# A change to a kernel

A Trainium2 kernel in raw Bass. Each change is traced through the code before it is run; then its result is given, and at the end why.

## The inputs

The reference program's inputs, by name, type and shape:

~~~text
L0_attn_in_features: float32 [32, 256, 128]
L0_attn_Wq: float32 [128, 128]
L0_attn_Wk: float32 [128, 128]
L0_attn_Wv: float32 [128, 128]
L0_attn_Wo: float32 [128, 128]
L0_ffn_integration_weight: float32 [128]
L0_ffn_mu: float32 [128]
L0_ffn_router_w1: float32 [128, 32]
L0_ffn_router_b1: float32 [32]
L0_ffn_router_w2: float32 [32, 8]
L0_ffn_router_b2: float32 [8]
L0_ffn_halt_w1: float32 [128, 32]
L0_ffn_halt_b1: float32 [32]
L0_ffn_halt_w2: float32 [32, 1]
L0_ffn_halt_b2: float32 [1]
L0_ffn_expert_w1: float32 [8, 256, 64]
L0_ffn_expert_b1: float32 [8, 64]
L0_ffn_expert_w2: float32 [8, 64, 384]
L0_ffn_expert_b2: float32 [8, 384]
L0_ffn_shared_w1: float32 [256, 64]
L0_ffn_shared_b1: float32 [64]
L0_ffn_shared_w2: float32 [64, 384]
L0_ffn_shared_b2: float32 [384]
L0_ffn_shared_weight: float32 []
L0_ffn_refine_w1: float32 [128, 256]
L0_ffn_refine_b1: float32 [256]
L0_ffn_refine_w2: float32 [256, 128]
L0_ffn_refine_b2: float32 [128]
L1_attn_time_maa_x: float32 [1, 1, 128]
L1_attn_time_maa_rg: float32 [1, 1, 128]
L1_attn_time_maa_wa: float32 [1, 1, 128]
L1_attn_time_maa_k: float32 [1, 1, 128]
L1_attn_time_maa_v: float32 [1, 1, 128]
L1_attn_time_maa_w1: float32 [128, 128]
L1_attn_time_maa_w2: float32 [4, 32, 128]
L1_attn_time_decay: float32 [1, 1, 128]
L1_attn_time_decay_w1: float32 [128, 64]
L1_attn_time_decay_w2: float32 [64, 128]
L1_attn_time_faaaa: float32 [1, 1, 2, 64]
L1_attn_time_aaaaa: float32 [1, 1, 128]
L1_attn_time_aaa_w1: float32 [128, 16]
L1_attn_time_aaa_w2: float32 [16, 128]
L1_attn_time_kkk_w1: float32 [128, 16]
L1_attn_time_kkk_w2: float32 [16, 128]
L1_attn_gate_w1: float32 [128, 128]
L1_attn_gate_w2: float32 [128, 128]
L1_attn_ma_w1: float32 [128, 16]
L1_attn_ma_w2: float32 [16, 128]
L1_attn_time_misc_a: float32 [1, 1, 128]
L1_attn_mk_w1: float32 [128, 16]
L1_attn_mk_w2: float32 [16, 128]
L1_attn_time_misc_k: float32 [1, 1, 128]
L1_attn_w_receptance: float32 [128, 128]
L1_attn_w_key: float32 [128, 128]
L1_attn_w_value: float32 [128, 128]
L1_attn_w_output: float32 [128, 128]
L1_attn_ln_w: float32 [128]
L1_attn_ln_b: float32 [128]
L1_ffn_conf_w: float32 [8, 128]
L1_ffn_conf_b: float32 [8]
L1_ffn_gate_w: float32 [8, 512, 128]
L1_ffn_up_w: float32 [8, 512, 128]
L1_ffn_down_w: float32 [8, 128, 512]
L1_ffn_wealth: float32 [8]
~~~

## The kernel

This version passes the check below. Parts that the changes do not touch are left out, as marked.

~~~python
from contextlib import ExitStack
from itertools import islice
import numpy as np
import concourse.bass as bass
from concourse import mybir
F32 = mybir.dt.float32
F32R = mybir.dt.float32r
BF16 = mybir.dt.bfloat16
U32 = mybir.dt.uint32
ALU = mybir.AluOpType
ACT = mybir.ActivationFunctionType
AX = mybir.AxisListType
# ... lines 13 to 27 left out
        self.e, self.at = e, {}
    def wait_ge(self, signal=None, *event):
        if signal is not None and not isinstance(self.e, Counting):
            n = signal.count[event]
            if n > self.at.get(signal.sem.name, 0):
                self.e.wait_ge(signal.sem, n)
                self.at[signal.sem.name] = n
class Counting:
    def then_inc(self, *a):
        return self
# ... lines 38 to 46 left out
        self.ids, self.n, self.at, self.before, self.given = list(ids), 0, {}, {}, {}
        self.held = {}
    def take(self, *use):
        i = self.ids[self.n % len(self.ids)]
        self.n += 1
        self.at[use], self.before[use] = i, self.held.get(i)
        self.held[i] = use
        return i
    def give(self, use, signal, *event):
        self.given[use] = (signal, *event)
    def free(self, *use):
        old = self.before[use]
        return self.given.get(old, ()) if old is not None else ()
# ... lines 60 to 65 left out
        self.ps = ctx.enter_context(nc.psum_tensor("ps", [128, 8, 512], F32))[:, :, :]
# ... lines 67 to 91 left out
        out, at = {}, 0
# ... lines 93 to 137 left out
def stage_a(c):
    ps, xT = c.ps, c.xT
# ... lines 140 to 160 left out
    zero = c.new_signal("a_zero")
# ... lines 162 to 167 left out
    misc = c.banks([4, 5])
# ... lines 169 to 180 left out
    def pool(pool):
        pool.e.memset(va, 0.0).then_inc(*zero("va"))
        pool.e.memset(nm, 0.0).then_inc(*zero("nm"))
# ... lines 184 to 297 left out
    def act(act):
# ... lines 299 to 306 left out
        def prep(u, s):
# ... lines 308 to 337 left out
            elif s == 11:
                k = misc.at.get(("wv", u), 0)
                act.wait_ge(feat, u, "wv")
                act.wait_ge(zero, "va")
# ... lines 342 to 361 left out
    def dve(dve):
# ... lines 363 to 414 left out
        def nm_split(b, h):
# ... lines 416 to 424 left out
            dve.wait_ge(zero, "nm")
# ... lines 426 to 465 left out
    p.update(wq=by_head(x["L0_attn_Wq"].T), wk=by_head(x["L0_attn_Wk"].T), wv=x["L0_attn_Wv"].T, wo=wo,
             ones=np.tile(np.kron(np.eye(4, dtype=np.float32), np.ones((1, 8), np.float32)).reshape(1, 128), (128, 1)))
    return stack(p, LAYOUT["A"])
PAIRS, SUBS, MACROS, ROW_B = 28, 92, 23, 131
# ... lines 470 to 480 left out
def top_two(dve, done, sc, desc, r, tmp, wide=(128, 64, 8)):
# ... lines 482 to 484 left out
    dbc = desc.rearrange("p (a e) -> p a e", a=1).broadcast_to(wide)
    def one(i, src, mx, oh):
        at = tmp[:, :, 2 + 4 * i:3 + 4 * i]
        dve.e.tensor_reduce(mx, src, AX.X, ALU.max).then_inc(*done(i, "max"))
        dve.wait_ge(done, i, "max")
        dve.e.tensor_tensor(cand, src, mx.broadcast_to(wide), ALU.is_equal).then_inc(*done(i, "eq"))
# ... lines 491 to 495 left out
        dve.e.tensor_tensor(oh, cand, at.broadcast_to(wide), ALU.is_equal).then_inc(*done(i, "hot"))
# ... lines 497 to 504 left out
def two_weights(dve, done, exped, r, tmp, event=("exp",)):
# ... lines 506 to 513 left out
        self.c, self.w, self.xc, self.sq, self.misc, self.out = c, w, xc, sq, misc, out
# ... lines 515 to 571 left out
def stage_b(c):
    ps, xT = c.ps, c.xT
# ... lines 574 to 585 left out
    hr = sb1([128, 2, 512])
# ... lines 587 to 600 left out
    x0, x1, v1, x2 = sb([128, 3, 512]), sb([128, 2, 512]), sb([128, 2, 512]), sb([128, 3, 512])
# ... lines 602 to 604 left out
    GP, L, G, U = sb([128, 2, 3, 512]), sb([128, 3, 512]), sb([128, 3, 512]), sb([128, 3, 512])
# ... lines 606 to 613 left out
    misc = c.banks([6, 7])
# ... lines 615 to 636 left out
    pairs = c.aps["wP"]
# ... lines 638 to 644 left out
    def sp(sp):
        sp.wait_ge(c.ended, "A")
        sp.wait_ge(tabled, "table")
        def weights(i):
# ... lines 649 to 651 left out
            for s in range(4):
                n = 4 * i + s
                own = sp.e.value_load(table[0:1, 1, n:n + 1], min_val=0, max_val=(PAIRS - 1) * 128)
                sp.e.dma_start(pw[:, i % HELD, s, :], pairs[bass.ds(own, 128), :]).then_inc(
# ... lines 656 to 659 left out
        for i in range(MACROS):
# ... lines 661 to 673 left out
            sp.e.dma_start(part, empty[:, 0:lot * ROW].rearrange("p (a k) -> p a k", a=1).broadcast_to(list(part.shape))
# ... lines 675 to 686 left out
    def pe(pe):
# ... lines 688 to 702 left out
        def score(bt):
# ... lines 704 to 708 left out
            for j in range(4):
                m = pe.e.matmul(own[:, :, j, :], hr[:, z, sub(j)], w["rw2"], start=False, stop=True,
# ... lines 711 to 734 left out
        def bring(i, _):
# ... lines 736 to 741 left out
            for n in range(2):
                k = misc.take("cb", i, n)
                pe.wait_ge(*misc.free("cb", i, n))
                for s in range(4):
                    m = pe.e.matmul(ps[:, k, sub(s)], xin[:, i % X_DEEP, s, 129 + n:130 + n].broadcast_to([128, 128]),
                                    w["ident"], start=(s == 0), stop=True, skip_group_check=True)
                m.then_inc(*cb_pe(i, n))
        def hidden(i, it):
            xi, wi = tile(x0, i) if it == 0 else x1[:, i % 2, :], pw[:, i % HELD, :, :]
# ... lines 751 to 826 left out
    def act(act):
# ... lines 828 to 837 left out
        def feel(bt):
# ... lines 839 to 842 left out
            act.e.activation(hr[:, bt % 2, :], ps[:, hidden_r.at.get((bt,), 0), :], ACT.Gelu,
# ... lines 844 to 882 left out
        def centre(i, it):
# ... lines 884 to 891 left out
            act.e.activation(xm[:, it, :], x1[:, i % 2, :] if it else tile(x0, i), ACT.Identity,
# ... lines 893 to 895 left out
        def soft(i, it):
            k, to = trio.at.get(("three", i, it, 1), 0), L if it else GP[:, 1, :, :]
# ... lines 898 to 927 left out
    def dve(dve):
# ... lines 929 to 934 left out
        dve.e.tensor_tensor(rf2.rearrange("p (m n) -> p m n", m=2), w["rf2"].rearrange("p (m n) -> p m n", m=2),
                            w["iw"].rearrange("p (m n) -> p m n", m=1).broadcast_to([128, 2, 128]), ALU.mult)
# ... lines 937 to 945 left out
        def choose(bt):
# ... lines 947 to 957 left out
            for e in range(7):
                m = dve.e.tensor_tensor(many[:, at:at + 7 - e, :], sel[:, e + 1:8, :],
                                        sel[:, e:e + 1, :].broadcast_to([128, 7 - e, 16]), ALU.mult)
# ... lines 961 to 968 left out
            if bt:
                dve.wait_ge(ranked, bt, "own")
                dve.e.tensor_tensor(prior, prior, run.rearrange("p (g j) -> p g j", j=1).broadcast_to([128, PAIRS, 16]),
# ... lines 972 to 976 left out
        def place(bt):
# ... lines 978 to 981 left out
            dve.e.tensor_tensor(upto, ps[:, k, 0:448].rearrange("p (g j) -> p g j", j=16),
                                w["base"].rearrange("p (g j) -> p g j", j=1).broadcast_to([128, PAIRS, 16]),
# ... lines 984 to 1027 left out
        by_sub = lambda v, n: v.rearrange("p (i a) -> p i a", a=1).broadcast_to([128, SUBS, n])
        by_key = lambda v, n: v.rearrange("p (a g) -> p a g", a=1).broadcast_to([128, SUBS, n])
        six, begun = (past[:, 0, :, 0:6], past[:, 0, :, 8:14]), tb[:, 5, :]
# ... lines 1031 to 1037 left out
        dve.e.tensor_reduce(begun, past[:, 1, :, :], AX.X, ALU.add).then_inc(*tabled("begun"))
        dve.wait_ge(tabled, "begun")
        dve.e.scalar_tensor_tensor(out=begun, in0=begun, scalar=-128.0, in1=w["count128"], op0=ALU.mult,
                                   op1=ALU.add).then_inc(*tabled("within"))
        dve.wait_ge(tabled, "within")
        dve.e.scalar_tensor_tensor(out=begun, in0=owner, scalar=float(AREA), in1=begun, op0=ALU.mult,
# ... lines 1044 to 1064 left out
        dve.e.tensor_copy(table[:, 0, :], begun)
        dve.e.tensor_copy(table[:, 1, :], tb[:, 4, :]).then_inc(*tabled("table"))
        dve.wait_ge(scattered)
        def bring(i, _):
# ... lines 1069 to 1073 left out
            dve.e.tensor_copy(tile(x0, i), ps[:, k, :]).then_inc(*x_dve(i))
# ... lines 1075 to 1081 left out
        def soft(i, it):
            k, to = trio.at.get(("three", i, it, 1), 0), L if it else GP[:, 1, :, :]
# ... lines 1084 to 1088 left out
            if it:
                dve.wait_ge(halt, i, it, "xm")
                dve.e.tensor_tensor(L, L, xm[:, 1:2, :].broadcast_to(one3), ALU.mult).then_inc(*upd(i, 1, "xm"))
# ... lines 1092 to 1094 left out
        def gates(i, it):
            if it == 0:
# ... lines 1097 to 1113 left out
                dve.e.tensor_tensor(GP[:, :, 0, :], GP[:, :, 0, :],
                                    hx.rearrange("p (a n) -> p a n", a=1).broadcast_to(two),
# ... lines 1116 to 1120 left out
                dve.e.scalar_tensor_tensor(out=x1[:, i % 2, :], in0=GP[:, 0, 0, :], scalar=-0.025, in1=tile(x0, i),
# ... lines 1122 to 1125 left out
            vb = vh.rearrange("p (a n) -> p a n", a=1).broadcast_to(one3)
# ... lines 1127 to 1132 left out
            dve.e.tensor_tensor(L, U, L, ALU.subtract).then_inc(*upd(i, 1, "next"))
            dve.wait_ge(upd, i, 1, "next")
            dve.e.tensor_tensor(L[:, 1:3, :], L[:, 1:3, :], cb[:, i % 3, :, :], ALU.mult).then_inc(*upd(i, 1, "c"))
            dve.wait_ge(gate, i, 1, 2)
            dve.wait_ge(upd, i, 1, "c")
            dve.e.scalar_tensor_tensor(out=G, in0=G, scalar=1.0, in1=L, op0=ALU.add,
# ... lines 1139 to 1174 left out
    def pool(pool):
        pool.wait_ge(c.ended, "A")
        pool.e.memset(empty, 0.0).then_inc(*blank("zero"))
        pool.wait_ge(blank, "zero")
# ... lines 1179 to 1190 left out
        pool.e.memset(hs[96:128, :, :], 0.0).then_inc(*ones("zero"))
        pool.wait_ge(ones, "zero")
        pool.e.memset(hs[96:97, :, :], 1.0).then_inc(*ones("h"))
        pool.wait_ge(ones, "h")
        def bring(i, _):
            if i >= 3:
                pool.wait_ge(three_s, i - 3, 1, 2)
            pool.e.tensor_copy(hots[:, i % 3, :].rearrange("p (s n) -> p s n", n=128),
                               hot[:, 4 * i:4 * i + 4].rearrange("p (s n) -> p s n", n=1)
                               .broadcast_to([128, 4, 128])).then_inc(*x_pool(i, "hot"))
# ... lines 1201 to 1203 left out
            pool.e.tensor_tensor(own, own, fixed.rearrange("p (s n) -> p s n", s=1).broadcast_to([128, 4, 128]),
# ... lines 1205 to 1217 left out
def pack_b(x):
# ... lines 1219 to 1225 left out
    p.update(rw1=np.concatenate([np.concatenate([z(128, 32 * q), f("router_w1"), z(128, 96 - 32 * q)], 1)
                                  for q in range(4)], 1), rb1=col(np.tile(f("router_b1"), 4)), rw2=np.concatenate([np.concatenate([z(32, 8 * q), f("router_w2"), z(32, 24 - 8 * q)], 1) for q in range(4)], 0),
             rb2=np.concatenate([np.tile(f("router_b2"), 16)[None], z(127, 128)], 0), desc=rows(np.arange(8, 0, -1)))
# ... lines 1229 to 1236 left out
    p["hw2"] = np.concatenate([z(64, 128), np.broadcast_to(f("halt_w2"), (32, 128)), z(32, 128)], 0)
    p["hb2"] = np.broadcast_to(f("halt_b2"), (128, 1))
    p["sw"] = np.broadcast_to(f("shared_weight"), (128, 1))
# ... lines 1240 to 1252 left out
    f = lambda n: x["L0_ffn_" + n]
    w1, b1, w2 = f("expert_w1"), f("expert_b1"), f("expert_w2")
    out = []
    for a in range(8):
        for b in range(a + 1, 8):
            out.append(np.concatenate([w1[a][0:128], w1[b][0:128], w1[a][128:256], w1[b][128:256],
                                       np.concatenate([w2[a], w2[b]], 0),
                                       np.concatenate([b1[a], b1[b]]).reshape(128, 1)], 1))
    return np.ascontiguousarray(np.concatenate(out, 0))
LAYOUT["C"] = [("mean", 128, 128), ("ident", 128, 128), ("eps", 128, 1), ("one", 128, 1), ("bones", 128, 128), ("bmean", 128, 128),
               ("masks", 128, 5 * 32), ("imask", 128, 32), ("reset", 128, 512),
               ("mw1", 128, 128), ("mw2", 128, 512), ("maa", 128, 5), ("td", 128, 1), ("fa", 128, 1),
               ("ab", 128, 3), ("wr", 128, 128), ("wk", 128, 128), ("wv", 128, 128), ("wo", 128, 128),
               ("gw1", 128, 128), ("gw2", 128, 128), ("waw1", 128, 128), ("kw1", 128, 128),
               ("waw2", 128, 384), ("kw2", 128, 256), ("lnw", 128, 1), ("lnb", 128, 1), ("gneps", 128, 1),
               ("k10ln2", 128, 1),
               ("cw", 128, 8), ("cbias", 128, 32), ("ones", 128, 128), ("wealth", 128, 8), ("desc", 128, 8),
# ... lines 1270 to 1278 stand in the diff
             "L": [(u, half) for u in range(16) for half in range(2)][1:],
             "S": [(u,) for u in range(16)]}
    at = {name: 0 for name in lanes}
    pace = {name: 0.0 for name in lanes}
    begun = {k: 0 for k in range(-4, 64)}
    done = {("E", 0), ("L", 0, 0)}
    def ready(name):
        if not lanes[name]:
            return False
        u = lanes[name][0][0]
        if name == "E":
# ... lines 1290 to 1296 stand in the diff
        at[name] += 1
        if name == "S" and at[name] == WRITTEN:
            done.add(("x", *lanes[name][0]))
        if at[name] == STEPS[name]:
            done.add((name, *lanes[name].pop(0)))
            at[name] = 0
        return step
    for n in range(STEPS["E"]):
        yield "E", 0, n
    for n in range(STEPS["L"]):
        yield "L", 0, 0, n
    active, k = [], 0
    while k < 64 or active:
        if k < 64 and (not active or (len(active) == 1 and begun[active[0]] >= HALFWAY)):
            while ("L", k // 4, k % 4 // 2) not in done:
                for name in ("L", "E", "S"):
                    if ready(name):
# ... lines 1314 to 1317 left out
        for a in list(active):
            yield "I", a, begun[a]
            begun[a] += 1
            if begun[a] == STEPS["I"]:
                active.remove(a)
            for name in lanes:
                pace[name] = min(pace[name] + PACE[name], 1.0 + PACE[name])
# ... lines 1325 to 1327 left out
    while lanes["S"]:
        yield advance("S")
def by(v, n):
    return v.rearrange("p (b n) -> p b n", n=n)
def stage_c(c):
    ps, xT = c.ps, c.xT
# ... lines 1334 to 1344 left out
    G = sb([128, 3, 16])
    Sx = sb([128, 3, 2, 64])
    LB = sb([128, 4, 2, 512])
    AR = sb([128, 5, 4, 2, 64])
    aR, rT = sb([128, 512]), sb([128, 2, 512])
    aT, bH, kH = (sb([128, 512]) for _ in range(3))
    MT = sb([128, 2, 2, 4, 32])
    TM = sb([128, 2, 4, 128])
    R = sb([128, 2, 2, 128])
    X1, AV, TT = sb([128, 2, 2, 32]), sb([128, 2, 2, 64]), sb([128, 2, 2, 32])
    Z = sb([128, 2, 2, 2, 3, 32])
# ... lines 1356 to 1365 left out
    tb = by(spare[:, 16 * TILES:19 * TILES], TILES)
    te = by(spare[:, 19 * TILES:19 * TILES + 16], 8)
    heads = (slice(0, 64), slice(64, 128))
    pairs, misc = c.banks([0, 2]), c.banks([4, 5, 6, 7])
    zero, hb_s = c.new_signal("c_zero"), c.new_signal("c_half_bias")
    e_pe, e_act, e_dve, e_pool = (c.new_signal(f"c_feat_{n}") for n in ("pe", "act", "dve", "pool"))
    l_act, l_dve, l_pool = (c.new_signal(f"c_level_{n}") for n in ("act", "dve", "pool"))
    i_pe, i_act, i_dve = (c.new_signal(f"c_chunk_{n}") for n in ("pe", "act", "dve"))
# ... lines 1374 to 1377 left out
    def levels_free(e, u, half):
        if u:
            e.wait_ge(i_pe, 4 * (u - 1) + 2 * half + 1, "tp")
    def levels_ready(e, u, half):
        e.wait_ge(e_dve, u, "G")
        e.wait_ge(l_act, u, half, "end")
        e.wait_ge(l_dve, u, half, "end")
        e.wait_ge(l_pool, u, half, "kh")
        e.wait_ge(l_pool, u, half, "e2", 3)
# ... lines 1387 to 1399 left out
    def pe(pe):
        pe.wait_ge(c.ended, "B")
        pe.wait_ge(c.loaded_c)
        def hold(k, n):
            pe.e.matmul(ps[:, k, 0:n], w["bones"], w["reset"][:, 0:n], start=True, stop=True, skip_group_check=True)
# ... lines 1405 to 1408 left out
        def feat(u, s):
# ... lines 1410 to 1435 left out
            elif s == 13:
                pe.wait_ge(e_act, u, "9a")
                pe.wait_ge(e_act, u, "9b")
                pe.wait_ge(zero, "c")
                one(u, "kk", w["kw2"][:, 0:128], P[9])
                one(u, "s0", w["waw2"][:, 128:256], P[8])
                one(u, "s1", w["waw2"][:, 256:384], P[8])
                one(u, "s2", w["kw2"][:, 128:256], P[9])
            elif s == 14:
                one(u, "dw", w["waw2"][:, 0:128], P[8])
            elif s == 19:
                pe.wait_ge(e_act, u, "kk2")
                one(u, "n", w["bones"], P[3])
        def chunk(k, s):
            u, tile, y = k // 4, k % 4, k % 2
            z, cols = u % 3, slice(k % 4 * 128, k % 4 * 128 + 128)
            mtv, quads = MT[:, y, :, :, :], [slice(32 * i, 32 * i + 32) for i in range(4)]
# ... lines 1453 to 1463 stand in the diff
                            ts = slice(tile * 128 + 32 * i, tile * 128 + 32 * i + 32)
                            for h, hr in enumerate(heads):
                                lhs = LB[hr, li, j, ts] if li < 4 else (bR2[hr, u % 2, ts] if j == 0 else kB[hr, z, ts])
                                if li < 5:
                                    m = pe.e.matmul(by(ps[q, b + h, at:at + 32], 16), lhs,
                                                    AR[hr, li, tile, :, 16 * i:16 * i + 16], start=(li == 0 and j == 0),
                                                    stop=True, skip_group_check=True)
# ... lines 1471 to 1488 stand in the diff
                for h, q in own:
                    m = pe.e.matmul(ps[q, b, h * 64 + 32:h * 64 + 64], mtv[q, h, 0, :], X1[q, y, h, :], start=False,
                                    stop=True, skip_group_check=True)
                m.then_inc(*i_pe(k, "z", 1))
                b = misc.take("av", k)
                pe.wait_ge(i_act, k, "tm")
                pe.wait_ge(*misc.free("av", k))
                for h, q in own:
# ... lines 1497 to 1509 stand in the diff
                    pe.e.matmul(new[q, h, lo:2, :], old[q, h, 2, :], old[q, h, lo:2, :], start=(h == 0), stop=False,
                                skip_group_check=True)
                for h, q in own:
                    pe.e.matmul(new[q, h, 2, :], old[q, h, 0, :], old[q, h, 2, :], start=False, stop=True,
                                skip_group_check=True)
                for h, q in own:
# ... lines 1516 to 1525 stand in the diff
                for h, q in own:
# ... lines 1527 to 1537 stand in the diff
                for h, q in own:
# ... lines 1539 to 1545 stand in the diff
                pe.wait_ge(*pairs.free("bd", k, 1))
                hold(b, 256)
                pe.wait_ge(i_act, k, "ap")
                pe.wait_ge(i_dve, k, "lev", 5)
                block = [(ch, h, quads[ch]) for ch in range(4) for h in range(2)]
                for ch, h, tr in block:
                    pe.e.matmul(ps[heads[h], ch, 0:64], R[tr, y, h, 0:64], TM[tr, y, 2, heads[h]], start=True,
                                stop=True, skip_group_check=True)
                for ch, h, tr in block:
                    pe.e.matmul(ps[heads[h], ch, 128:160], R[tr, y, h, 0:64], mtv[tr, h, 1, :], start=False, stop=True,
                                skip_group_check=True)
                for ch, h, tr in block:
                    pe.e.matmul(ps[heads[h], ch, 64:128], TM[tr, y, 2, heads[h]], R[tr, y, h, 64:128],
                                start=False, stop=False, skip_group_check=True)
                for ch, h, tr in block:
                    pe.e.matmul(ps[heads[h], ch, 64:128], TM[tr, y, 3, heads[h]], TM[tr, y, 1, heads[h]],
                                start=False, stop=True, skip_group_check=True)
                for ch, h, tr in block:
                    pe.e.matmul(ps[heads[h], ch, 160:192], TM[tr, y, 1, heads[h]], mtv[tr, h, 3, :], start=False,
                                stop=False, skip_group_check=True)
                for ch, h, tr in block:
                    m = pe.e.matmul(ps[heads[h], ch, 160:192], R[tr, y, h, 64:128], mtv[tr, h, 1, :], start=False,
                                    stop=True, skip_group_check=True)
                m.then_inc(*i_pe(k, "bd"))
        def state(u, s):
            z, s = u % 2, s - 1
            if 0 <= s <= 6:
                ck = s + 1
                cur = Sx[:, s % 3, :, :]
                if ck < 7:
                    k = misc.take("s", u, ck)
                    pe.wait_ge(*misc.free("s", u, ck))
                    hold(k, 256)
                pe.wait_ge(s_dve, u, "S", s)
                if ck < 7:
                    pe.wait_ge(i_act, 4 * u + 3, "bd")
                    for b in range(2):
                        for hr in heads:
                            m = pe.e.matmul(ps[hr, k, b * 64:b * 64 + 64], BN[hr, z, ck, b, 0:64], cur[hr, b, :],
# ... lines 1585 to 1596 left out
            elif s == 8:
                k = misc.take("fc", u)
                pe.wait_ge(*misc.free("fc", u))
                hold(k, 256)
# ... lines 1601 to 1628 left out
            elif s == 18:
                k = misc.take("rl", u)
                pe.wait_ge(*misc.free("rl", u))
                hold(k, 256)
# ... lines 1633 to 1643 left out
            elif s == 22:
                k = misc.take("rk", u)
                pe.wait_ge(*misc.free("rk", u))
                hold(k, 256)
# ... lines 1648 to 1652 left out
        for step in steps_c():
            if step[0] == "E":
                feat(*step[1:])
            elif step[0] == "I":
                chunk(*step[1:])
            elif step[0] == "S":
# ... lines 1659 to 1663 left out
    def act(act):
# ... lines 1665 to 1673 left out
        def feat(u, s):
# ... lines 1675 to 1715 left out
            elif s == 12:
                tbl(EXP_TANH)
                act.wait_ge(e_pe, u, "xk")
                act.wait_ge(zero, "ranks")
# ... lines 1720 to 1757 left out
        def level(u, half, s):
            z, hc = u % 2, slice(half * 256, half * 256 + 256)
            if s == 1:
                act.wait_ge(l_dve, u, half, "E")
                act.e.activation(toend, toend, ACT.Exp).then_inc(*l_act(u, half, "E"))
            elif 3 <= s <= 14 and s % 3 == 1:
                li = (s - 3) // 3
                act.wait_ge(l_dve, u, half, "d", li)
                act.e.activation(Dm[:, li % 2, :], Dm[:, li % 2, :], ACT.Exp).then_inc(*l_act(u, half, "f", li))
            elif s == 16:
                tl = slice(2 * half, 2 * half + 2)
                aRight = aR[:, hc].rearrange("p (b k n) -> p b k n", k=2, n=1)[:, :, 1, :]
                act.wait_ge(e_dve, u, "a")
                levels_free(act, u, half)
                act.e.activation(AR[:, 4, tl, 0, :].rearrange("p t (b n) -> p t b n", n=1),
                                 aRight.rearrange("p (t b) n -> p t b n", t=2),
                                 ACT.Copy).then_inc(*l_act(u, half, "end"))
# ... lines 1775 to 1788 stand in the diff
                                 ACT.Copy).then_inc(*i_act(k, "z", 1))
                misc.give(("z", k, 1), i_act, k, "z", 1)
                b = misc.at.get(("av", k), 0)
# ... lines 1792 to 1816 stand in the diff
                act.e.activation(by(Y[:, z, cols], 32), ps[:, 0:4, 160:192], ACT.Copy).then_inc(*i_act(k, "q"))
                act.e.activation(BN[:, z, c_:c_ + 4, tile // 2, :], ps[:, 0:4, 0:128],
                                 ACT.Copy).then_inc(*i_act(k, "bd"))
                for i in range(2):
                    pairs.give(("bd", k, i), i_act, k, "bd")
        def state(u, s):
            s -= 1
            if s == 9:
                tbl(NLE)
                act.wait_ge(s_dve, u, "yc")
                act.e.activation(fin[1], fin[0], ACT.Square).then_inc(*s_act(u, "sq"))
            elif s == 10:
                tbl(NLE)
                k = misc.at.get(("fv", u), 0)
                act.wait_ge(s_pe, u, "fv")
                act.e.activation(fin[1], ps[:, k, :], ACT.Ln, bias=w["gneps"]).then_inc(*s_act(u, "ln"))
                misc.give(("fv", u), s_act, u, "ln")
# ... lines 1834 to 1847 left out
            elif s == 18:
# ... lines 1849 to 1857 left out
                act.e.activation(row[:, 0, :, 0:128], by(ps[:, k, :], 128), ACT.Copy).then_inc(*r_act(u, "row"))
# ... lines 1859 to 1862 left out
        do = dict(E=feat, L=level, I=chunk, S=state)
        for step in steps_c():
            do[step[0]](*step[1:])
    def dve(dve):
# ... lines 1867 to 1869 left out
        def feat(u, s):
# ... lines 1871 to 1880 left out
            elif s == 2:
# ... lines 1882 to 1884 left out
                xn3, xx3 = by(P[0], 256), by(P[1], 256)
# ... lines 1886 to 1912 left out
                dve.wait_ge(e_pool, u, "mix", 3)
                dve.e.tensor_scalar(P[0], bank("dw"), w["td"], -0.5, ALU.add, ALU.add)
                dve.e.tensor_scalar(P[1], bank("dw"), w["td"], -40.0, ALU.add, ALU.max).then_inc(*e_dve(u, "dw"))
                misc.give(("e", u, "dw"), e_dve, u, "dw")
            elif s == 16:
                dve.wait_ge(e_act, u, "wln")
                dve.e.tensor_scalar(P[1], P[1], -1.0, -0.5, ALU.mult, ALU.add).then_inc(*e_dve(u, "sp"))
                dve.wait_ge(e_dve, u, "sp")
                dve.e.tensor_tensor(P[0], P[0], P[1], ALU.min).then_inc(*e_dve(u, "w"))
            elif s == 19:
                dve.wait_ge(e_pe, u, "n")
                dve.e.tensor_scalar(P[3], bank("n"), 1e-24, None, ALU.max).then_inc(*e_dve(u, "n"))
                misc.give(("e", u, "n"), e_dve, u, "n")
            elif s == 21:
                dve.wait_ge(e_act, u, "nrs")
                last_levels_read(dve, u)
                dve.e.scalar_tensor_tensor(out=aR, in0=P[4], scalar=-1.0, in1=P[3], op0=ALU.mult,
# ... lines 1930 to 1936 stand in the diff
                dve.e.scalar_tensor_tensor(out=P[6], in0=P[5], scalar=-1.0, in1=P[6], op0=ALU.add,
                                           op1=ALU.mult).then_inc(*e_dve(u, "ma1"))
                dve.wait_ge(e_dve, u, "ma1")
                dve.e.tensor_tensor(P[6], P[5], P[6], ALU.subtract).then_inc(*e_dve(u, "ma2"))
                dve.wait_ge(e_dve, u, "ma2")
                dve.e.tensor_tensor(P[2], P[2], P[6], ALU.mult).then_inc(*e_dve(u, "k1"))
            elif s == 23:
                dve.wait_ge(e_pool, u, "wmk")
                dve.e.tensor_scalar(P[7], P[7], 0.0, None, ALU.min).then_inc(*e_dve(u, "mk"))
            elif s == 25:
                dve.wait_ge(e_act, u, "mk")
                dve.wait_ge(e_dve, u, "k1")
                feat_free(dve, u)
                dve.e.tensor_tensor(kB[:, z, :], P[2], P[7], ALU.mult).then_inc(*e_dve(u, "k"))
            elif s == 26:
                dve.wait_ge(e_dve, u, "w")
# ... lines 1953 to 1956 left out
        def level(u, half, s):
            z, hc = u % 3, slice(half * 256, half * 256 + 256)
            Wh, past = W[:, hc], level_before(u, half)
            aRh, bRh, rh = aR[:, hc], bR2[:, u % 2, hc], rB[:, z, hc]
            if s == 0:
                levels_free(dve, u, half)
                dve.wait_ge(e_dve, u, "W")
                if past[0] >= 0:
                    dve.wait_ge(l_pool, *past, "kh")
                dve.e.tensor_copy(by(aT[:, hc], 32)[:, :, 0:1], by(aRh, 32)[:, :, 0:1])
                dve.e.tensor_tensor(by(toend, 32), by(Wh, 32)[:, :, 31:32].broadcast_to([128, 8, 32]), by(Wh, 32),
                                    ALU.subtract).then_inc(*l_dve(u, half, "E"))
            elif 3 <= s <= 16 and (s % 3 != 1 or s == 16) and s != 15:
                li = min((s - 3) // 3, 4)
                hs = HS[li]
                v = lambda t: t.rearrange("p (b k n) -> p b k n", k=2, n=hs)
                bl = lambda t: t.rearrange("p (b n) -> p b n", n=2 * hs)
                by4 = lambda t: t.rearrange("p (t b) n -> p t b n", t=2)
                tl = slice(2 * half, 2 * half + 2)
                dm = Dm[:, li % 2, :] if li < 4 else F1[:, hc]
                aro, rro = (AR[:, li, tl, kind, :].rearrange("p t (b n) -> p t b n", n=hs) for kind in range(2))
                if s % 3 == 0:
                    mid = bl(Wh)[:, :, hs - 1:hs].broadcast_to([128, 256 // (2 * hs), hs])
                    dve.wait_ge(e_dve, u, "W")
                    if li >= 2:
                        dve.wait_ge(l_pool, u, half, "e2", li - 2)
                    elif past[0] >= 0:
                        dve.wait_ge(l_pool, *past, "e2", li + 2)
                    dve.e.tensor_tensor(v(dm)[:, :, 0, :], mid, v(Wh)[:, :, 0, :], ALU.subtract)
                    dve.e.tensor_tensor(v(dm)[:, :, 1, :], v(Wh)[:, :, 1, :], mid,
                                        ALU.subtract).then_inc(*l_dve(u, half, "d", li))
                else:
                    dve.wait_ge(*((l_act, u, half, "f", li) if li < 4 else (e_act, u, "F")))
                    dve.wait_ge(zero, "c")
                    levels_free(dve, u, half)
                    if li < 4:
                        dve.e.tensor_tensor(v(LB[:, li, 0, hc])[:, :, 0, :], v(bRh)[:, :, 0, :], v(dm)[:, :, 0, :],
                                            ALU.mult)
                        dve.e.tensor_tensor(aro, by4(v(aRh)[:, :, 1, :]), by4(bl(dm)[:, :, hs - 1:2 * hs - 1]), ALU.mult)
                    m = dve.e.tensor_tensor(rro, by4(v(rh)[:, :, 1, :]), by4(v(dm)[:, :, 1, :]), ALU.mult)
                    m.then_inc(*l_dve(u, half, *(("es", li) if li < 4 else ("end",))))
        def chunk(k, s):
# ... lines 1999 to 2010 stand in the diff
                    src = both[:, :, 32 * li:32 * li + 32]
                    if li < 5:
                        hs = HS[li]
                        out = mtq.rearrange("p q (b k n) -> p q b k n", k=2, n=hs)[:, :, :, 1, :]
                        src = src.rearrange("p q (b n) -> p q b n", n=hs)
                        msk = w["masks"][:, li * 32:li * 32 + 32].rearrange("p (q b n) -> p q b n", q=1, n=hs)
                        msk = msk.broadcast_to([128, 4, 32 // hs, hs])
                    else:
                        out = mtq[:, :, 32:64]
                        msk = by(w["imask"], 32).broadcast_to([128, 4, 32])
# ... lines 2021 to 2035 stand in the diff
                                    ALU.add).then_inc(*i_dve(k, "q"))
        def state(u, s):
            z, z3 = u % 2, u % 3
            A, Bf, Cf = fin
            gv = G[:, z3, :].rearrange("p (b c) -> p b c", b=2)
            s -= 1
            if s < 0:
                dve.wait_ge(i_act, 4 * u + 3, "bd")
                if u:
                    dve.wait_ge(s_pe, u - 1, "y", 7, 1)
                dve.e.tensor_copy(Sx[:, 0, :, :], BN[:, z, 0, :, 64:128]).then_inc(*s_dve(u, "S", 0))
            elif s <= 6:
                ck = s + 1
                cur, nxt = Sx[:, s % 3, :, :], Sx[:, ck % 3, :, :]
                if ck < 7:
                    k = misc.at.get(("s", u, ck), 0)
                    dve.wait_ge(s_dve, u, "S", s)
# ... lines 2053 to 2057 left out
                    dve.e.tensor_tensor(nxt, cur, gv[:, :, ck:ck + 1].broadcast_to([128, 2, 64]),
# ... lines 2059 to 2063 left out
                    dve.e.tensor_tensor(nxt, nxt, by(ps[:, k, 0:128], 64), ALU.add).then_inc(*s_dve(u, "S", ck))
                    misc.give(("s", u, ck), s_dve, u, "S", ck)
                for h in range(2):
                    rows, k = slice(64 * h, 64 * h + 64), misc.at.get(("y", u, ck, h), 0)
                    yv = by(Y[:, z, :], 256)[rows, :, ck * 32:ck * 32 + 32]
                    dve.wait_ge(s_pe, u, "y", ck, h)
                    dve.wait_ge(i_act, 4 * u + 3, "q")
                    dve.e.tensor_tensor(yv, yv, by(ps[rows, k, 0:64], 32), ALU.add).then_inc(*s_dve(u, "y", ck, h))
# ... lines 2072 to 2128 left out
            elif s == 21:
# ... lines 2130 to 2138 left out
                if u:
                    dve.wait_ge(r_dve, u, "own")
                    dve.e.tensor_tensor(prior, prior, run.rearrange("p (e j) -> p e j", j=1).broadcast_to([128, 8, 4]),
# ... lines 2142 to 2146 left out
            elif s == 22:
                dve.wait_ge(r_pe, u, "rank")
                dve.e.tensor_tensor(slot, by(ps[:, misc.at.get(("rk", u), 0), 0:32], 4), by(w["base4"], 4),
# ... lines 2150 to 2175 left out
        def each(v):
            return v.rearrange("p (a e) -> p a e", a=1).broadcast_to([128, 4, 8])
        def best(u, i, src, hot):
# ... lines 2179 to 2181 left out
            dve.e.tensor_tensor(cand, src, top.broadcast_to([128, 4, 8]), ALU.is_equal).then_inc(*r_dve(u, "eq", i))
# ... lines 2183 to 2187 left out
            dve.e.tensor_tensor(hot, cand, first.broadcast_to([128, 4, 8]), ALU.is_equal).then_inc(*r_dve(u, "hot", i))
        do = dict(E=feat, L=level, I=chunk, S=state)
# ... lines 2190 to 2193 left out
        tiles = lambda v: v.rearrange("p (a e) -> p a e", a=1).broadcast_to([128, TILES, 8])
# ... lines 2195 to 2204 left out
        dve.e.tensor_tensor(cmp[:, 0, :, :], w["count"].rearrange("p (i a) -> p i a", a=1)
                            .broadcast_to([128, TILES, 8]), tiles(last), ALU.is_ge).then_inc(*tabled("past"))
# ... lines 2207 to 2225 left out
    def pool(pool):
        pool.wait_ge(c.ended, "B")
        pool.e.memset(LB, 0.0)
        pool.e.memset(P[9], 0.0).then_inc(*zero("ranks"))
        pool.e.memset(MT, 0.0).then_inc(*zero("c"))
# ... lines 2231 to 2240 left out
        def level(u, half, s):
            z, hc = u % 3, slice(half * 256, half * 256 + 256)
            aRh, bRh, rh, kh = aR[:, hc], bR2[:, u % 2, hc], rB[:, z, hc], kB[:, z, hc]
            Fh = F[:, hc]
            if s == 0:
                pool.wait_ge(e_act, u, "F")
                levels_free(pool, u, half)
                if u >= 2:
                    pool.wait_ge(i_dve, 4 * (u - 2) + 2 * half + 1, "q")
                pool.e.tensor_tensor(by(aT[:, hc], 32)[:, :, 1:32], by(aRh, 32)[:, :, 1:32], by(Fh, 32)[:, :, 0:31],
                                     ALU.mult)
                pool.e.tensor_tensor(rT[:, u % 2, hc], rh, Fh, ALU.mult)
            elif s == 2:
                pool.wait_ge(l_act, u, half, "E")
                pool.e.tensor_tensor(bH[:, hc], bRh, toend, ALU.mult)
                pool.e.tensor_tensor(kH[:, hc], kh, toend, ALU.mult).then_inc(*l_pool(u, half, "kh"))
            elif 3 <= s <= 14 and s % 3 == 2:
                li = (s - 3) // 3
                v = lambda t: t.rearrange("p (b k n) -> p b k n", k=2, n=HS[li])
                pool.wait_ge(l_act, u, half, "f", li)
                pool.e.tensor_tensor(v(LB[:, li, 1, hc])[:, :, 0, :], v(kh)[:, :, 0, :],
                                     v(Dm[:, li % 2, :])[:, :, 0, :], ALU.mult).then_inc(*l_pool(u, half, "e2", li))
# ... lines 2263 to 2276 left out
        for step in steps_c():
            if step[0] == "E":
                feat(*step[1:])
            elif step[0] == "L":
                level(*step[1:])
            elif step[0] == "S":
                state(*step[1:])
    return dict(pe=pe, act=act, dve=dve, pool=pool)
def pack_c(x):
# ... lines 2286 to 2298 left out
    p["imask"] = np.tile(np.eye(32, dtype=np.float32), (4, 1))
# ... lines 2300 to 2307 left out
    p.update(wr=f("w_receptance").T, wk=f("w_key").T, wv=f("w_value").T, wo=f("w_output").T,
             gw1=f("gate_w1"), gw2=f("gate_w2"), lnw=col(f("ln_w")), lnb=col(f("ln_b")),
             gneps=np.full((128, 1), 0.00064, np.float32), k10ln2=np.full((128, 1), 10 * np.log(2), np.float32))
# ... lines 2311 to 2318 left out
    p.update(cw=g("conf_w").T, cbias=np.concatenate([np.tile(g("conf_b"), 4)[None], z(127, 32)], 0),
             ones=np.ones((128, 128), np.float32), wealth=every(g("wealth")), desc=every(np.arange(8, 0, -1)),
             before=(i[:, None] < i[None, :]).astype(np.float32), reset4=every(i[0:32] % 4 != 0),
             base4=every(i[0:32] // 4 * AREA), count=every(np.arange(TILES)),
             count512=every(np.arange(TILES) * SLOTS_D),
             place=place.reshape(128, 128).astype(np.uint32).view(np.float32))
# ... lines 2325 to 2329 left out
def prepare(c, sb):
# ... lines 2331 to 2343 left out
    pairs = areas.rearrange("n p (a m) -> n p a m", m=8 * ROW_B)
    rest = c.xB[PAIRS * AREA:ROWS_B, :].rearrange("(p k) c -> p k c", p=128)
    def sp(sp):
# ... lines 2347 to 2359 left out
        for n in range(14):
            sp.e.dma_start(pairs[n], empty.rearrange("p (a m) -> p a m", a=1).broadcast_to([128, 16, 8 * ROW_B])
                           ).then_inc(*c.paired("area", n))
        sp.e.dma_start(rest, empty[:, 0:ROW_B].rearrange("p (k c) -> p k c", k=1).broadcast_to([128, SUBS, ROW_B])
                       ).then_inc(*c.paired("rest"))
    def pool(pool):
        pool.e.memset(empty, 0.0).then_inc(*blank("zero"))
        pool.wait_ge(blank, "zero")
# ... lines 2368 to 2402 left out
def stage_d(c):
    ps, xT = c.ps, c.xT
# ... lines 2405 to 2414 left out
    gb, ub, acc, misc = c.banks([2, 3]), c.banks([4, 5]), c.banks([0, 1]), c.banks([6, 7])
# ... lines 2416 to 2517 left out
    def dve(dve):
# ... lines 2519 to 2544 left out
        def back(i, _):
# ... lines 2546 to 2549 left out
            dve.e.tensor_tensor(yr[:, i % 2, :, :], ps[:, k, :].rearrange("p (s n) -> p s n", n=128),
                                xin[:, i % DEEP, :, 129:130].broadcast_to([128, 4, 128]), ALU.mult).then_inc(*y_dve(i))
# ... lines 2552 to 2590 left out
    ps, xT = c.ps, c.xT
# ... lines 2592 to 2598 left out
    misc = c.banks([2, 3, 4, 5, 6, 7])
# ... lines 2600 to 2718 left out
def kernel(**inputs):
# ... lines 2720 to 2726 left out
    aps = {k: nc.dram_tensor("in_" + k, a.shape, F32, kind="ExternalInput").ap() for k, a in arrays.items()}
    aps["out"] = nc.dram_tensor("out_0", (NT, D), F32, kind="ExternalOutput").ap()
# ... lines 2729 to 2731 left out
~~~

## The check

Each version is built for the chip and then run in the instruction-level simulator with its race detector on. The run must end, and the outputs must be finite and agree with the reference within bounds. A version can fail by a data race, a semaphore race, a deadlock, NaN or inf, wrong values, a read of memory that it has not written, or a refusal by the build. The simulator fills memory that was never written with NaN and refuses most reads of bytes that still belong to an earlier tile.

## Change 1, to the kernel above

~~~diff
--- before.py
+++ after.py
@@ -1270,9 +1270,9 @@
                ("before", 128, 128), ("reset4", 128, 32), ("base4", 128, 32), ("place", 128, 128),
                ("count", 128, 39), ("count512", 128, 39)]
 HS = (16, 8, 4, 2, 1)
-HALFWAY = 4
-STEPS = {"E": 29, "L": 17, "I": 9, "S": 35}
-PACE = {"E": 1.05, "L": 1.2, "S": 1.2}
+HALFWAY = 5
+STEPS = {"E": 29, "L": 17, "I": 10, "S": 35}
+PACE = {"E": 0.9, "L": 1.05, "S": 1.05}
 WRITTEN = 16
 def steps_c():
     lanes = {"E": [(u,) for u in range(1, 16)],
@@ -1290,7 +1290,7 @@
             return (at["E"] < 9 or u < 3 or ("x", u - 3) in done) and (at["E"] < 21 or ("L", u - 1, 1) in done)
         if name == "L":
             k = 4 * (u - 1) + 2 * lanes["L"][0][1] + 1
-            return ("E", u) in done and (k < 0 or begun[k] >= 2)
+            return ("E", u) in done and (k < 0 or begun[k] >= 3)
         return begun[4 * u + 3] == STEPS["I"]
     def advance(name):
         step = (name, *lanes[name][0], at[name])
@@ -1453,11 +1453,13 @@
             own = [(h, q) for h in range(2) for q in quads]
             def turn(n):
                 return Z[:, y, n % 2, :, :, :]
-            if s == 0:
-                b = pairs.take("lev", k)
-                levels_ready(pe, u, tile // 2)
-                pe.wait_ge(*pairs.free("lev", k))
-                for li in range(6):
+            if s <= 1:
+                if s == 0:
+                    pairs.take("lev", k)
+                    levels_ready(pe, u, tile // 2)
+                    pe.wait_ge(*pairs.free("lev", k))
+                b = pairs.at.get(("lev", k), 0)
+                for li in range(3 * s, 3 * s + 3):
                     for j in range(2):
                         at = j * 256 + li * 32
                         for i, q in enumerate(quads):
@@ -1471,18 +1473,19 @@
                                 else:
                                     m = pe.e.matmul(ps[q, b + h, at:at + 32], lhs, rB[hr, z, ts], start=False, stop=True,
                                                     skip_group_check=True)
-                m.then_inc(*i_pe(k, "lev"))
-            elif s == 1:
+                m.then_inc(*i_pe(k, "lev", s))
+            elif s == 2:
                 b = misc.take("tp", k)
                 pe.wait_ge(*misc.free("tp", k))
                 hold(b, 128)
                 for n, src in enumerate((aT[:, cols], vB[:, z, cols], bH[:, cols], kH[:, cols])):
                     m = pe.e.transpose(ps[:, b, n * 128:n * 128 + 128], src, w["ident"])
                 m.then_inc(*i_pe(k, "tp"))
-            elif s == 2:
+            elif s == 3:
                 b = misc.take("z", k, 1)
+                pe.wait_ge(*misc.free("z", k, 1))
+                hold(b, 256)
                 pe.wait_ge(i_dve, k, "x0")
-                pe.wait_ge(*misc.free("z", k, 1))
                 for h, q in own:
                     pe.e.matmul(ps[q, b, h * 64:h * 64 + 32], X1[q, y, h, :], mtv[q, h, 0, :], start=(h == 0), stop=True,
                                 skip_group_check=True)
@@ -1497,13 +1500,14 @@
                     m = pe.e.matmul(ps[q, b, h * 64:h * 64 + 64], mtv[q, h, 2, :], TM[q, y, 1, h * 64:h * 64 + 64],
                                     start=(h == 0), stop=True, skip_group_check=True)
                 m.then_inc(*i_pe(k, "av"))
-            elif s <= 5:
-                n = s - 2
+            elif s <= 6:
+                n = s - 3
                 b, old = misc.take("z", k, n + 1), turn(n)
+                pe.wait_ge(*misc.free("z", k, n + 1))
+                hold(b, 256)
                 if n == 1:
                     pe.wait_ge(i_dve, k, "p0")
                 pe.wait_ge(i_act, k, "z", n)
-                pe.wait_ge(*misc.free("z", k, n + 1))
                 new = ps[:, b, 0:192].rearrange("p (h a n) -> p h a n", h=2, a=3)
                 lo = 0 if n < 3 else 1
                 for h, q in own:
@@ -1516,10 +1520,11 @@
                     m = pe.e.matmul(new[q, h, 1, :], w["imask"][q, :], old[q, h, 1, :], start=False, stop=True,
                                     skip_group_check=True)
                 m.then_inc(*i_pe(k, "z", n + 1))
-            elif s == 6:
+            elif s == 7:
                 b, old = misc.take("tt", k), turn(4)
+                pe.wait_ge(*misc.free("tt", k))
+                hold(b, 256)
                 pe.wait_ge(i_act, k, "z", 4)
-                pe.wait_ge(*misc.free("tt", k))
                 for h, q in own:
                     pe.e.matmul(ps[q, b, h * 32:h * 32 + 32], old[q, h, 2, :], old[q, h, 1, :], start=(h == 0), stop=False,
                                 skip_group_check=True)
@@ -1527,11 +1532,12 @@
                     m = pe.e.matmul(ps[q, b, h * 32:h * 32 + 32], w["imask"][q, :], old[q, h, 1, :], start=False,
                                     stop=True, skip_group_check=True)
                 m.then_inc(*i_pe(k, "tt"))
-            elif s == 7:
+            elif s == 8:
                 b = misc.take("ap", k)
+                pe.wait_ge(*misc.free("ap", k))
+                hold(b, 256)
                 pe.wait_ge(i_act, k, "tt")
                 pe.wait_ge(i_act, k, "av")
-                pe.wait_ge(*misc.free("ap", k))
                 for h, q in own:
                     pe.e.matmul(ps[q, b, h * 128:h * 128 + 64], TT[q, y, h, :], TM[q, y, 0, h * 64:h * 64 + 64],
                                 start=(h == 0), stop=True, skip_group_check=True)
@@ -1539,7 +1545,7 @@
                     m = pe.e.matmul(ps[q, b, h * 128 + 64:h * 128 + 128], TT[q, y, h, :], AV[q, y, h, :], start=False,
                                     stop=True, skip_group_check=True)
                 m.then_inc(*i_pe(k, "ap"))
-            elif s == 8:
+            elif s == 9:
                 b = pairs.take("bd", k, 0)
                 pairs.take("bd", k, 1)
                 pe.wait_ge(*pairs.free("bd", k, 0))
@@ -1775,14 +1781,14 @@
         def chunk(k, s):
             u, tile, y = k // 4, k % 4, k % 2
             z, cols = u % 2, slice(k % 4 * 128, k % 4 * 128 + 128)
-            if s == 1:
+            if s == 2:
                 b = misc.at.get(("tp", k), 0)
                 act.wait_ge(i_pe, k, "tp")
                 if k >= 2:
                     act.wait_ge(i_pe, k - 2, "bd")
                 act.e.activation(TM[:, y, :, :], by(ps[:, b, :], 128), ACT.Copy).then_inc(*i_act(k, "tm"))
                 misc.give(("tp", k), i_act, k, "tm")
-            elif s == 2:
+            elif s == 3:
                 b = misc.at.get(("z", k, 1), 0)
                 act.wait_ge(i_pe, k, "z", 1)
                 act.e.activation(Z[:, y, 1, :, 0:3:2, :], ps[:, b, 0:128].rearrange("p (h a n) -> p h a n", h=2, a=2),
@@ -1792,25 +1798,25 @@
                 act.wait_ge(i_pe, k, "av")
                 act.e.activation(AV[:, y, :, :], by(ps[:, b, 0:128], 64), ACT.Copy).then_inc(*i_act(k, "av"))
                 misc.give(("av", k), i_act, k, "av")
-            elif 3 <= s <= 5:
-                n = s - 1
+            elif 4 <= s <= 6:
+                n = s - 2
                 b, lo = misc.at.get(("z", k, n), 0), 0 if n < 4 else 1
                 act.wait_ge(i_pe, k, "z", n)
                 act.e.activation(Z[:, y, n % 2, :, lo:3, :],
                                  ps[:, b, 0:192].rearrange("p (h a n) -> p h a n", h=2, a=3)[:, :, lo:3, :],
                                  ACT.Copy).then_inc(*i_act(k, "z", n))
                 misc.give(("z", k, n), i_act, k, "z", n)
-            elif s == 6:
+            elif s == 7:
                 b = misc.at.get(("tt", k), 0)
                 act.wait_ge(i_pe, k, "tt")
                 act.e.activation(TT[:, y, :, :], by(ps[:, b, 0:64], 32), ACT.Copy).then_inc(*i_act(k, "tt"))
                 misc.give(("tt", k), i_act, k, "tt")
-            elif s == 7:
+            elif s == 8:
                 b = misc.at.get(("ap", k), 0)
                 act.wait_ge(i_pe, k, "ap")
                 act.e.activation(R[:, y, :, :], by(ps[:, b, 0:256], 128), ACT.Copy).then_inc(*i_act(k, "ap"))
                 misc.give(("ap", k), i_act, k, "ap")
-            elif s == 8:
+            elif s == 9:
                 c_ = (tile % 2) * 4
                 act.wait_ge(i_dve, k, "q")
                 unit_free(act, u)
@@ -1930,7 +1936,7 @@
                                            op1=ALU.mult).then_inc(*e_dve(u, "a"))
                 dve.wait_ge(e_dve, u, "a")
                 if u >= 2:
-                    dve.wait_ge(i_pe, 4 * (u - 2) + 3, "lev")
+                    dve.wait_ge(i_pe, 4 * (u - 2) + 3, "lev", 1)
                 dve.e.scalar_tensor_tensor(out=bR, in0=aR, scalar=-1.0, in1=P[5], op0=ALU.mult,
                                            op1=ALU.mult).then_inc(*e_dve(u, "b"))
             elif s == 22:
@@ -1999,12 +2005,13 @@
             u, tile, y = k // 4, k % 4, k % 2
             z, cols = u % 2, slice(k % 4 * 128, k % 4 * 128 + 128)
             mtv = MT[:, y, :, :, :]
-            if s == 0:
+            if s <= 1:
                 b = pairs.at.get(("lev", k), 0)
-                dve.wait_ge(i_pe, k, "lev")
-                dve.wait_ge(zero, "c")
-                if k >= 2:
-                    dve.wait_ge(i_pe, k - 2, "bd")
+                dve.wait_ge(i_pe, k, "lev", s)
+                if s == 0:
+                    dve.wait_ge(zero, "c")
+                    if k >= 2:
+                        dve.wait_ge(i_pe, k - 2, "bd")
                 both = ps[:, b:b + 2, :].rearrange("p h (j n) -> p (h j) n", j=2)
                 mtq = mtv.rearrange("p h (j a) n -> p (h j) (a n)", j=2)
                 def level(li):
@@ -2021,15 +2028,16 @@
                     if li:
                         dve.wait_ge(i_dve, k, "lev", li - 1)
                     dve.e.copy_predicated(out, msk.bitcast(U32), src).then_inc(*i_dve(k, "lev", li))
-                for li in range(5):
+                for li in (range(3), (3, 4))[s]:
                     level(li)
-                dve.wait_ge(i_dve, k, "lev", 4)
-                dve.e.transpose(X1[:, y, :, :], mtv[:, :, 0, :]).then_inc(*i_dve(k, "x0"))
-                dve.e.tensor_tensor(Z[:, y, 1, :, 1, :], mtv[:, :, 0, :], by(w["imask"], 32).broadcast_to([128, 2, 32]),
-                                    ALU.add).then_inc(*i_dve(k, "p0"))
-                level(5)
-                pairs.give(("lev", k), i_dve, k, "lev", 5)
-            elif s == 8:
+                if s == 1:
+                    dve.wait_ge(i_dve, k, "lev", 4)
+                    dve.e.transpose(X1[:, y, :, :], mtv[:, :, 0, :]).then_inc(*i_dve(k, "x0"))
+                    dve.e.tensor_tensor(Z[:, y, 1, :, 1, :], mtv[:, :, 0, :],
+                                        by(w["imask"], 32).broadcast_to([128, 2, 32]), ALU.add).then_inc(*i_dve(k, "p0"))
+                    level(5)
+                    pairs.give(("lev", k), i_dve, k, "lev", 5)
+            elif s == 9:
                 dve.wait_ge(i_pe, k, "bd")
                 unit_free(dve, u)
                 dve.e.tensor_tensor(by(Q[:, z, cols], 32), ps[:, 0:4, 128:160], by(rT[:, z, cols], 32),
~~~

### Trace

1. Hunks in order.
- Constants: `HALFWAY` 4→5, `STEPS["I"]` 9→10, `PACE` lowered; this alters the interleave in `steps_c`.
- `ready("L")`: `begun[k] >= 3`.
- PE `chunk`: "lev" is split into s=0 (li 0..2) and s=1 (li 3..5) on `pairs` banks b, b+1; the event becomes `i_pe(k,"lev",s)`.
- PE s=2 is "tp"; s=3 "z1" gains `hold(b, 256)` with the `misc.free` wait moved in front.
- PE s=4..6, 7, 8: renumbered, each with `hold(b, 256)` after the free wait.
- PE s=9 "bd": renumbered.
- ACT `chunk`: renumbered.
- DVE `feat`: the wait becomes `"lev", 1`.
- DVE `chunk`: s=0 does levels 0..2 after `"lev", 0`; s=1 does levels 3, 4, the transpose, p0, level 5 and the give; "q" moves to s=9.

2. Renumbering. PE s=4,5,6 gives n=1,2,3 and events `"z",2..4`. ACT s=4,5,6 gives n=2,3,4 and waits on those events. s=7 tt, s=8 ap and s=9 bd agree on PE, ACT and DVE. Every event waited on is produced.

3. `ready("L")`. `levels_free` waits on `i_pe(k,"tp")` with k = 4(u-1)+2·half+1. "tp" is now step 2, emitted once `begun[k]` is 3. The new threshold matches. "tp" follows both lev halves on PE, and matmuls complete in program order, so `LB` and `AR` are still covered. The DVE `feat` wait on `"lev", 1` names the last read of `bR2` (li=5), which is also right.

4. Schedule by hand. Chunk 0 runs alone for steps 0..4. When `begun[0]` = 5, chunk 1 joins. The order inside a tick is `for a in list(active)`, older first: I0.5, I1.0, lanes; I0.6, I1.1; I0.7, I1.2; I0.8, I1.3; I0.9, I1.4. Chunk 0 leaves with `begun[1]` = 5, so chunk 2 starts on the next pass: I1.5, I2.0; I1.6, I2.1; and so on.

5. `pairs` takes, ids [0, 2]. lev0 gets 0 (n=0). lev1 at I1.0 gets 2 (n=1). bd0 at I0.9 takes 0 then 2 (n=2,3), with before = lev0 and lev1. lev1 is given at I1.1, which precedes I0.9, and the DVE chain to `"lev",5` needs only PE steps I1.0 and I1.1, already issued. lev2 gets 0 (n=4) with before = (bd,0,0), given by ACT at I0.9. bd1 takes 2 (n=5, before (bd,0,1)) and 0 (n=6, before lev2, given at I2.1). lev3 gets 2 (n=7). bd2 takes 0 and 2 (before (bd,1,1) and lev3). The rotation stays consistent to k=63, where no later lev exists. No wait cycle arises from `pairs`.

6. Accumulation bits across the split. `start=(li == 0 and j == 0)` clears the bits on each quadrant of banks b and b+1 in s=0. s=1 writes fresh columns with start=False. Between I(k).0 and I(k).1 PE runs I(k-1).6 and lane steps, which write `misc` banks 4..7. No start lands in the pair banks, so the bits of columns 96..191 and 352..447 are still clear and those matmuls overwrite. Values hold.

7. The new `hold(b, 256)`. It writes `ps[:, b, 0:256]` with start=True, after `misc.free`, so the previous reader of the bank has finished. Operands `w["bones"]` and `w["reset"][:, 0:256]` are SBUF and loaded under `c.loaded_c`; the output is 1 KiB, inside one bank. Then h=0 matmuls run with `start=(h == 0)` for each q, clearing all bits of the bank on that quadrant, so h=1 and later groups with start=False find clear bits and overwrite. In s=4..6, `new[q,h,2]` was cleared by the start and overwritten, and `new[q,h,1]` accumulates imask·old onto the first group, as intended. With lo=1, `new[:, :, 0]` keeps hold data, but ACT reads `lo:3` only. The hold leaves no garbage in read columns. The hold uses the full array and the next matmul uses a row tile in the same bank; a wait instruction may already be met, and whether such a pair collides the Trainium skill does not say beyond different row tiles of one tiling mode.

8. `misc` ordering. Moving the free wait ahead of the data waits only reorders waits on PE. Each bank's previous use is four takes back. In the printed steps every give of a `misc` bank sits in the same step as its take; the lane steps are partly left out and are not judged.

9. The split and the pair banks. Does DVE read a bank while PE writes it? PE writes in s=1:
`pe.e.matmul(by(ps[q, b + h, at:at + 32], 16), ...)`, at = j·256 + li·32, for li=3..5, all four quadrants q, banks b and b+1.
DVE in s=0 reads `both = ps[:, b:b + 2, :]...`, `src = both[:, :, 32 * li:32 * li + 32]` for li=0..2, all 128 partitions, banks b and b+1, after `dve.wait_ge(i_pe, k, "lev", s)` with s=0.

10. What orders PE s=1 after DVE s=0? In PE the waits `levels_ready` and `pairs.free` sit under `if s == 0`. s=1 has none. For k=0: PE issues li 0..2 into banks 0 and 1, increments `"lev",0`, then I0.1 follows with at most a few lane steps between, and chunk 0 has no older chunk. DVE is released by `"lev",0` and begins `copy_predicated` on columns 0..31 and 256..287 of banks 0 and 1 while PE writes columns 96..127 and 352..383 of the same banks. Lane steps in between wait on events of other engines; these could order PE after DVE's levels only when such a step falls between and waits, directly or through another engine, on an event DVE emits after its I(k).0, which is not assured on each of 64 chunks. For a middle chunk, PE's I(k-1).6 lies between and waits on `misc.free` and `i_act(k-1,"z",3)`; ACT produces that from PE's I(k-1).5, with no dependence on DVE's `"lev"` events of chunk k. The first printed PE wait on DVE's work for chunk k is `i_dve(k,"x0")` at s=3, too late.

11. The columns are disjoint (0..95 and 256..351 read, 96..191 and 352..447 written), so no byte is shared. The Trainium skill, "PSUM — Partial Sum Buffer", states that two engines on one bank and quadrant collide even at disjoint columns, and that PSUM must be guarded by bank and quadrant rather than by address. Here banks and all four quadrants coincide. Before the change the single `"lev"` event came after all six levels, so DVE never read while PE wrote these banks; the split removes that order.

12. Remaining DVE places. `level(3)` waits on `"lev",2` and s=1 waits on `i_pe(k,"lev",1)`, so reads of columns 96 onward are ordered. The `zero` and `k-2,"bd"` waits in s=0 precede all `MT` writes in DVE's FIFO queue.

13. Weighing. Renumbering, the holds, the bits and the bank rotation close. The pair banks do not: from chunk 0 on, a TensorE write and a VectorE read share banks 0 and 1 with no semaphore between them. A fault in unseen lane steps under the new pace is only possible and would rank behind it. The forecast is a PSUM bank conflict reported as a data race, with some chance that the detector goes by bytes and lets it pass.

Verdict before the run: it fails with a data race (chance of passing: 22 in 100).

### Result

The version failed with a data race.

~~~text
PsumBankConflict: PSUM bank conflict (core 0): DVE READ(ps) and the earlier PE WRITE(ps) both use PSUM bank 0, partitions 0-31, and nothing orders them: the earlier instruction is PE instruction #8572 and engine DVE is only synchronized with PE instructions through #8547.
Prior Instruction I-10133 :  PE Matmult out=[dt.float32@ps_set+384:[[4096, 32], [1, 32]]] in=[dt.float32@t105_set+2048:[[2560, 64], [64, 2], [1, 16]], dt.float32@t95_set:[[1536, 64], [1, 32]]] start_tensor_calc=False stop_tensor_calc=True tile_size=(64, 32) tile_position=(0, 0) 
Current Instruction I-43903 : DVE CopyPredicated wait:S[s_c_chunk_pe]>=1 out=[dt.float32@t111_set+16:[[512, 128], [32, 8], [1, 16]]] in=[dt.uint32@t91_set+514:[[4118, 128], [0, 4], [1, 32]], dt.float32@ps_set:[[4096, 128], [256, 4], [1, 32]]]  update:S[s_c_chunk_dve]++1
~~~

## Trying a fix

Step 10 found this. The message shows chunk 0: `CopyPredicated`, released by `s_c_chunk_pe` at 1, reads bank 0 for level 0, against PE's write at column 384 (li=4, j=1). PE's s=1 must wait for `i_dve(k, "lev", 2)`, which keeps the split.

~~~diff
--- before.py
+++ after.py
@@ -1460,4 +1460,6 @@
                     pe.wait_ge(*pairs.free("lev", k))
                 b = pairs.at.get(("lev", k), 0)
+                if s == 1:
+                    pe.wait_ge(i_dve, k, "lev", 2)
                 for li in range(3 * s, 3 * s + 3):
                     for j in range(2):
~~~

DVE's levels 0 to 2 now finish reading both pair banks before PE writes li 3 to 5, and DVE reads again only after `"lev", 1`. DVE emits level 2 in its I(k).0, which needs only earlier PE steps, so no wait cycle arises. Written-bits are untouched. The remaining risk is a fault in left-out lane steps under the new pace, or between the new holds and row tiles in the `misc` banks, that the first fault hid. Chance of passing: 85 in 100.

The patched version passed the check.

The run confirms that the wait on `i_dve(k, "lev", 2)` removes the conflict without a deadlock; the patched version was not run on a chip. It cures the fault: PE no longer writes the pair banks while DVE reads levels 0 to 2. It gives up the overlap of PE's li 3 to 5 with those reads, and keeps the split of the steps. The new holds and the pace were not tested alone. One sentence of the try is too narrow: DVE's I(k).0 needs more than earlier PE steps, since it also waits on `zero` for `"c"`, which Pool raises with a memset near its start. That wait depends on no later PE step, so the order it argues for holds.

## Why change 1 failed

No byte is shared. The rule comes from the Trainium skill, "PSUM — Partial Sum Buffer": two engines on one bank and quadrant collide even at disjoint columns, with an error status and wrong reads, so a chip can be harmed too where the two accesses overlap in time (not run). Before the change the single `"lev"` event followed all six levels, and that protected these lines.

The trace in hindsight. The forecast was right, and steps 9 to 11 decided it. One detail of step 4 is false: it paces the lanes after both chunk steps of a tick, but the printed `for name in lanes` stands inside `for a in list(active)`, so the pace rises after each chunk step. The lane steps likely follow there too, in left-out lines. The order of the chunk steps and the forecast do not change. The message settles step 13's doubt: the detector goes by bank and partitions, not bytes. Step 8, the claim of step 6 about the banks of the lane steps, and the lane argument of step 10 rested on left-out lines. The patched version leaves the `hold(b, 256)` calls alone and passes, so step 7's doubt is no fault in the check; on a chip it is not run. The trace named no second fault.

To carry over. When a matmul group is split so that a reader starts on the first part early, check whether the later part writes the same PSUM bank and quadrant; disjoint columns do not separate them. The later part can take another bank or other quadrants, known to be free and with its own start flag, or wait on the reader.
